# A change to a kernel

A Trainium2 kernel in raw Bass for eight cores. Each change is traced through the code before it is run; then its result is given, and at the end why.

## The inputs

From the reference program:

~~~python
kernel_name = 'mk_macaron_d1_jaxref_2048_9d6e54'
def setup_inputs(seed: int = 0):
    np.random.seed(seed)
    _w = jnp.asarray
    def _L0_attn_setup():
        import jax, jax.numpy as jnp
        import numpy as np
        EPS = 1.1920929e-07
        def _rms(x):
            return x * jax.lax.rsqrt(jnp.mean(x * x, axis=-1, keepdims=True) + EPS)
        key = jax.random.key(seed)
        k0, k1, k2, k3 = jax.random.split(key, 4)
        B, S, D, DFF = (4, 2048, 2048, 8192)
        x = jax.random.normal(k0, (B, S, D), dtype=jnp.float32)
        w_qkv = jax.random.normal(k1, (3 * D, D), dtype=jnp.float32) * 0.02
        w_swiglu = jax.random.normal(k2, (2 * DFF, D), dtype=jnp.float32) * 0.02
        w_out = jax.random.normal(k3, (D, DFF), dtype=jnp.float32) * 0.02
        return {'x': x, 'w_qkv': w_qkv, 'w_swiglu': w_swiglu, 'w_out': w_out}
    _L0_attn_in = _L0_attn_setup()
    def _L0_ffn_setup():
        import jax, jax.numpy as jnp
        import numpy as np
        NUM_EXPERTS_PER_TOK = 2
        key = jax.random.key(seed)
        k1, k2, k3, k4 = jax.random.split(key, 4)
        B, S, D, O, E = (4, 2048, 2048, 2048, 8)
        x = jax.random.normal(k1, (B, S, D), dtype=jnp.float32)
        gate_w = jax.random.normal(k2, (E, D), dtype=jnp.float32) * (1.0 / np.sqrt(D))
        expert_w = jax.random.normal(k3, (E, O, D), dtype=jnp.float32) * (1.0 / np.sqrt(D))
        expert_b = jax.random.normal(k4, (E, O), dtype=jnp.float32) * 0.01
        return {'x': x, 'gate_w': gate_w, 'expert_w': expert_w, 'expert_b': expert_b}
    _L0_ffn_in = _L0_ffn_setup()
    _d = {
        "L0_attn_x": _L0_attn_in["x"],
        "L0_attn_w_qkv": _L0_attn_in["w_qkv"],
        "L0_attn_w_swiglu": _L0_attn_in["w_swiglu"],
        "L0_attn_w_out": _L0_attn_in["w_out"],
        "L0_ffn_gate_w": _L0_ffn_in["gate_w"],
        "L0_ffn_expert_w": _L0_ffn_in["expert_w"],
        "L0_ffn_expert_b": _L0_ffn_in["expert_b"],
    }
    _x0 = _d["L0_attn_x"]
    _d["L0_attn_x"] = jax.random.normal(jax.random.fold_in(jax.random.key(seed), 1), (8, 2048, 2048), dtype=_x0.dtype)
    del _x0
    return _d
~~~

## The kernel

This version passes the check below. Parts that the changes do not touch are left out, as marked.

~~~python
import numpy as np
import ml_dtypes
import concourse.bass as bass
import concourse.mybir as mybir
from concourse.bass_utils import run_bass_kernel_spmd
from contextlib import ExitStack
F32 = mybir.dt.float32
BF16 = mybir.dt.bfloat16
I32 = mybir.dt.int32
AF = mybir.ActivationFunctionType
ALU = mybir.AluOpType
AX = mybir.AxisListType
S = 2048
DM = 2048
DFF = 8192
NE = 8
NT = S // 128
ND = DM // 128
HALF = S // 2
NTH = NT // 2
EPS_RMS = 1.1920929e-07
EPS_LN = 1e-5
N_CORES = 8
ROW_BYTES = 8192
SB_BASE = 20448
SB_LIMIT = 229344
NBLK = 39
NEVEN = 20
MINB = 1
NQ = 16
WROW = 32768 // NQ
SKIP = 1 << 20
CREV, CTHR, CTOK = 0, 8, 24
CPOS = CTOK + NT
CODD = CPOS + NBLK
CVTH = CODD + NBLK
CSLOT = CVTH + NBLK
CQ = CSLOT + NBLK
CPART = CQ + NQ
CP16 = CPART + 1
NCST = CP16 + 1
def route_constants():
    p = np.arange(128, dtype=np.float32)[:, None]
    cst = np.zeros((128, NCST), np.float32)
    cst[:, CREV:CREV + 8] = 8.0 - np.arange(8)
    cst[:, CTHR:CTHR + 16] = 128.0 * np.arange(16)
    cst[:, CTOK:CTOK + NT] = 128.0 * np.arange(NT) + p
    step = np.arange(NBLK)
    cst[:, CPOS:CPOS + NBLK] = np.where(step % 2 == 0, step // 2, -1 - step // 2)
    cst[:, CODD:CODD + NBLK] = step % 2
    cst[:, CVTH:CVTH + NBLK] = np.where(step % 2 == 0, 0, NEVEN)
    cst[:, CSLOT:CSLOT + NBLK] = step + float(NBLK) * p
    cst[:, CQ:CQ + NQ] = np.arange(NQ)
    cst[:, CPART:CPART + 1] = p
    cst[:, CP16:CP16 + 1] = float(NQ) * p
    tail = np.zeros((128, NBLK, 4), np.int32)
    tail[:, :, 0] = S + np.arange(128)[:, None]
    tail[:, :, 1] = np.array([-1.0], np.float32).view(np.int32)[0]
    return cst, tail.reshape(128, NBLK * 4)
class Sem:
    __slots__ = ("h", "n")
    def __init__(self, nc, name):
        self.h = nc.alloc_semaphore(name)
        self.n = 0
    def inc(self, instr, k=1):
        instr.then_inc(self.h, k)
        self.n += k
        return instr
def build_program():
    nc = bass.Bass("TRN2", target_bir_lowering=False)
    d = nc.dram_tensor
    x_in = d("x", [S, DM], F32, kind="ExternalInput").ap()
    wqkvT_p2 = d("wqkvT_p2", [48, 128, DM], F32, kind="ExternalInput").ap()
    wuT_blk = d("wuT_blk", [64, 128, DM], F32, kind="ExternalInput").ap()
    wgT_blk = d("wgT_blk", [64, 128, DM], F32, kind="ExternalInput").ap()
    wout_blk = d("wout_blk", [4, 4, 128, 16 * 512], F32, kind="ExternalInput").ap()
    gateT = d("gateT", [DM, NE], F32, kind="ExternalInput").ap()
    expb = d("expb", [NE, DM], F32, kind="ExternalInput").ap()
    wexp_dram = d("wexp_d", [NE * 128 * NQ, WROW], F32, kind="ExternalInput").ap()
    y_out = d("y", [S, DM], F32, kind="ExternalOutput").ap()
    xs = d("xs", [S, DM], F32, kind="Internal").ap()
    def xsp(row):
        return xs, row
    scr_r = d("scr_r", [2, NT, 128], F32, kind="Internal").ap()
    qkv_dram = d("qkvd", [3 * DM, S], F32, kind="Internal").ap()
    c_ident_bf = nc.inline_tensor(np.eye(128, dtype=ml_dtypes.bfloat16), "c_ib").ap()
    c_ident_f = nc.inline_tensor(np.eye(128, dtype=np.float32), "c_if").ap()
    c_eps = nc.inline_tensor(
        np.tile(np.array([[EPS_LN, EPS_RMS, 1e-6, 0.0]], dtype=np.float32), (128, 1)),
        "c_eps").ap()
    cst_np, tail_np = route_constants()
    c_cst = nc.inline_tensor(cst_np, "c_cst").ap()
    c_tail = nc.inline_tensor(tail_np, "c_tail").ap()
    c_tri = nc.inline_tensor(np.triu(np.ones((128, 128)), 1).astype(ml_dtypes.bfloat16), "c_tri").ap()
    def at(name, shape, dtype, offset):
        offset += SB_BASE
        per = int(np.prod(shape[1:])) * mybir.dt.size(dtype)
        assert offset + per <= SB_LIMIT, f"sbuf overflow {name}: {offset + per}"
        return nc.alloc_sbuf_tensor_at(name, list(shape), dtype, offset=offset)
    o = [0]
    def nxt(name, shape, dtype):
        per = int(np.prod(shape[1:])) * mybir.dt.size(dtype)
        off = (o[0] + 31) // 32 * 32
        t = at(name, shape, dtype, off)
        o[0] = off + per
        return t
    ident_bf = nxt("ident_bf", [128, 128], BF16)
    ident_f = nxt("ident_f", [128, 128], F32)
    ones1_f = nxt("ones1_f", [1, 128], F32)
    gateT_bf = nxt("gateT_bf", [128, ND * NE], BF16)
    expb_bf = nxt("expb_bf", [128, DM], BF16)
    tri_bf = nxt("tri_bf", [128, 128], BF16)
    ones_bf = nxt("ones_bf", [128, 128], BF16)
    cst = nxt("cst", [128, NCST], F32)
    zeros = nxt("zeros", [128, HALF], F32)
    ceps = nxt("ceps", [128, 4], F32)
    assert o[0] <= 12288, o[0]
    o[0] = 12288
    lnsc = nxt("lnsc", [128, 48], F32)
    rq_all = nxt("rq_all", [128, NT], F32)
    rk_all = nxt("rk_all", [128, NT], F32)
    rqkT = nxt("rqkT", [NT, 128], F32)
    ln_tm_off = (o[0] + 31) // 32 * 32
    ln_tm = nxt("ln_tm", [128, DM], BF16)
    o[0] += 8192
    rqh_row = at("rqh_row", [1, HALF], F32, ln_tm_off)
    rkh_row = at("rkh_row", [1, HALF], F32, ln_tm_off + 4096)
    stats_all = nxt("stats_all", [128, NT * 8 * 6], F32)
    rkb = nxt("rkb", [128, HALF], F32)
    assert o[0] <= 49152, o[0]
    R1, R2, R2B, R3 = 49152, 114688, 147456, 180224
    yT = at("yT", [128, ND * S], BF16, R1)
    lnT = at("lnT", [128, ND * S], BF16, R2)
    h_sg = at("h_sg", [128, 16 * HALF], BF16, R2)
    wob = [at(f"wob{i}", [128, 16 * 512], BF16, R2B + i * 16384) for i in range(2)]
    wst = [at(f"wst{i}", [128, ND * 128], BF16, R3 + i * 4096) for i in range(2)]
    at1 = at("at1", [128, HALF], F32, R3 + 8192)
    at2 = at("at2", [128, HALF], F32, R3 + 12288)
    at3 = at("at3", [128, HALF], F32, R3 + 16384)
    at4 = at("at4", [128, HALF], F32, R3 + 20480)
    rqb = at("rqb", [128, HALF], F32, R3 + 24576)
    silu_t = at("silu_t", [128, HALF], F32, ln_tm_off)
    tmpout = [at(f"tmpout{i}", [128, 512], F32, ln_tm_off + 4096 + i * 2048)
              for i in range(4)]
    qkv_sb = [at(f"qkvsb{i}", [128, DM], F32, R3 + 8192 + i * 8192) for i in range(2)]
    accq = at("accq", [128, DM], F32, R1)
    acck = at("acck", [128, DM], F32, R1 + 8192)
    sq_t = at("sq_t", [128, DM], F32, R1 + 16384)
    ones_col = at("ones_col", [128, 1], F32, R1 + 24576)
    sk_row = at("sk_row", [1, DM], F32, R1 + 24608)
    vstrip = [at(f"vstrip{i}", [128, 512], F32, ln_tm_off + 8192 + i * 2048)
              for i in range(2)]
    ctx = ExitStack()
    pb = [ctx.enter_context(nc.psum_tensor(f"pb{i}", [128, 512], F32)) for i in range(8)]
    def pbf(i):
        return pb[i][:].bitcast(BF16)
    sems = {}
    def S_(name):
        if name not in sems:
            sems[name] = Sem(nc, "s_" + name)
        return sems[name]
    s_x = S_("x")
    s_pe = S_("pe")
    s_ve = S_("ve")
    s_se = S_("se")
    s_ev = S_("ev")
    s_ev2 = S_("ev2")
    s_sp = S_("sp")
    s_ad = S_("ad")
    s_od = S_("od")
    s_slq = [S_("slq0"), S_("slq1"), S_("slq2"), S_("slq3")]
    s_xl2 = [S_("xl2a"), S_("xl2b"), S_("xl2c"), S_("xl2d")]
    spill_q = [[], [], [], []]
    spill_all = []
    last_tr = [None]
    s_rr = S_("rr")
    adp_sems = [S_("adp0"), S_("adp1"), S_("adp2"), S_("adp3")]
    wsets = {}
    for nm in ("A", "B", "C", "D"):
        wsets[nm] = {"ld": [S_("wl" + nm + "0"), S_("wl" + nm + "1")], "i": 0, "done": []}
    def w_stream(g, setname, buf_list, src_ap):
        ws = wsets[setname]
        i = ws["i"]
        buf = buf_list[i % 2]
        if ws.get("pre"):
            sem, val = ws["pre"].pop(0)
            g.wait_ge(sem.h, val)
        if i >= 2:
            sem, val = ws["done"][i - 2]
            g.wait_ge(sem.h, val)
        ws["ld"][i % 2].inc(g.dma_start(
            out=buf[:], in_=src_ap, max_dma_last_dim=ROW_BYTES), 16)
        ws["i"] = i + 1
        return buf
    def vedge(v, instr):
        s_ve.inc(instr)
        v.wait_ge(s_ve.h, s_ve.n)
    def sedge(e, instr):
        s_se.inc(instr)
        e.wait_ge(s_se.h, s_se.n)
    blk_ctx = nc.Block()
    blk = blk_ctx.__enter__()
    s_bar = S_("bar")
    bar_n = [0]
    def barrier():
        bar_n[0] += 1
        tgt = 5 * bar_n[0]
        for ename in ("sync", "tensor", "vector", "scalar", "gpsimd"):
            def _f(e, tgt=tgt):
                e.drain()
                e.nop().then_inc(s_bar.h, 1)
                e.wait_ge(s_bar.h, tgt)
            getattr(blk, ename)(_f)
    s_cg = S_("cg")
    @blk.vector
    def _(v):
        v.memset(ones1_f[:], 1.0)
        s_ve.inc(v.memset(zeros[:], 0.0))
        s_ve.inc(v.memset(expb_bf[:], 0.0))
        s_ve.inc(v.memset(ones_bf[:], 1.0))
    @blk.sync
    def _(sy):
        s_x.inc(sy.dma_start(out=ident_bf[:], in_=c_ident_bf[:]), 16)
        s_x.inc(sy.dma_start(out=ceps[:], in_=c_eps[:]), 16)
        s_x.inc(sy.dma_start(out=ident_f[:], in_=c_ident_f[:]), 16)
        s_x.inc(sy.dma_start(out=cst[:], in_=c_cst[:]), 16)
        s_x.inc(sy.dma_start(out=tri_bf[:], in_=c_tri[:]), 16)
        sy.wait_ge(s_x.h, s_x.n)
    @blk.gpsimd
    def _(g):
        s_cg.inc(g.dma_start(out=gateT_bf[:].rearrange("p (c e) -> p c e", e=NE),
                             in_=gateT.rearrange("(c p) e -> p c e", p=128)), 16)
        g.wait_ge(s_ve.h, 2)
        s_cg.inc(g.dma_start(out=expb_bf[0:NE, :], in_=expb), 16)
        g.wait_ge(s_cg.h, s_cg.n)
    barrier()
    s_lnt = S_("lnt")
    ln2_tm = [at(f"ln2tm{i}", [128, DM], BF16, R3 + i * 4096) for i in range(2)]
    a1f32 = [at(f"a1f{i}", [128, DM], F32, R3 + 8192 + i * 8192) for i in range(2)]
    def emit_ln_stats(srcs, sb, pre_wait=()):
        n = len(srcs)
        L = lnsc
        @blk.vector
        def _(v):
            for s_, n_ in pre_wait:
                v.wait_ge(s_.h, n_)
            for ci in range(n):
                for i in range(4):
                    ins = v.bn_stats(stats_all[:, (sb + ci) * 24 + i * 6:
                                               (sb + ci) * 24 + (i + 1) * 6],
                                     srcs[ci][:, i * 512:(i + 1) * 512])
            vedge(v, ins)
            for ci in range(n):
                ins = v.bn_aggr(L[:, 2 * (sb + ci):2 * (sb + ci) + 2],
                                stats_all[:, (sb + ci) * 24:(sb + ci) * 24 + 24])
            vedge(v, ins)
    def emit_ln_batch(srcs, dst_lnT, col_of, rms_fold, accum_rows=None,
                      sb=0, prev_tr=None, pre_wait=(), skip_stats=False,
                      src_ready=None):
        n = len(srcs)
        L = lnsc
        mean_str = L[:, 2 * sb:2 * (sb + n):2]
        var_str = L[:, 2 * sb + 1:2 * (sb + n):2]
        rsd = L[:, 16 + sb:16 + sb + n]
        scl = L[:, 24 + sb:24 + sb + n]
        bia = L[:, 32 + sb:32 + sb + n]
        tmp = L[:, 40 + sb:40 + sb + n]
        if not skip_stats:
            emit_ln_stats(srcs, sb, pre_wait=pre_wait)
        @blk.scalar
        def _(e):
            e.wait_ge(s_ve.h, s_ve.n)
            sedge(e, e.activation(rsd, var_str, AF.Ln, bias=ceps[:, 0:1]))
            sedge(e, e.activation(rsd, rsd, AF.Exp, scale=-0.5))
        if rms_fold:
            @blk.vector
            def _(v):
                v.wait_ge(s_se.h, s_se.n)
                vedge(v, v.tensor_tensor(tmp, rsd, rsd, op=ALU.mult))
                vedge(v, v.tensor_tensor(tmp, var_str, tmp, op=ALU.mult))
            @blk.scalar
            def _(e):
                e.wait_ge(s_ve.h, s_ve.n)
                sedge(e, e.activation(tmp, tmp, AF.Ln, bias=ceps[:, 1:2]))
                sedge(e, e.activation(tmp, tmp, AF.Exp, scale=-0.5))
        @blk.vector
        def _(v):
            v.wait_ge(s_se.h, s_se.n)
            if rms_fold:
                vedge(v, v.tensor_tensor(scl, rsd, tmp, op=ALU.mult))
            else:
                vedge(v, v.tensor_copy(scl, rsd))
            ins = v.scalar_tensor_tensor(bia, mean_str, -1.0, scl,
                                         op0=ALU.mult, op1=ALU.mult)
            vedge(v, ins)
        affine_se = [0] * n
        affine_ve = [0] * n
        sc_ready = s_ve.n
        ad_marks = [adp_sems[0].n, adp_sems[1].n]
        width = dst_lnT.shape[1] // ND
        def emit_affine(ci):
            @blk.scalar
            def _(e):
                e.wait_ge(s_ve.h, sc_ready)
                if src_ready is not None:
                    e.wait_ge(src_ready[ci][0].h, src_ready[ci][1])
                if ci >= 2:
                    e.wait_ge(s_pe.h, tr_done[ci - 2])
                elif prev_tr is not None:
                    e.wait_ge(s_pe.h, prev_tr[ci])
                ins = e.activation(ln2_tm[ci % 2][:], srcs[ci][:], AF.Identity,
                                   bias=L[:, 32 + sb + ci:33 + sb + ci],
                                   scale=L[:, 24 + sb + ci:25 + sb + ci])
                s_se.inc(ins)
            affine_se[ci] = s_se.n
            if accum_rows is not None:
                @blk.vector
                def _(v):
                    if src_ready is not None:
                        v.wait_ge(src_ready[ci][0].h, src_ready[ci][1])
                    v.wait_ge(adp_sems[ci % 2].h, ad_marks[ci % 2])
                    ins = v.tensor_scalar(a1f32[ci % 2][:], srcs[ci][:],
                                          L[:, 24 + sb + ci:25 + sb + ci],
                                          L[:, 32 + sb + ci:33 + sb + ci],
                                          op0=ALU.mult, op1=ALU.add)
                    vedge(v, ins)
            affine_ve[ci] = s_ve.n
        tr_done = [0] * n
        emit_affine(0)
        for ci in range(n):
            col = col_of(ci)
            @blk.tensor
            def _(t):
                t.wait_ge(s_se.h, affine_se[ci])
                t.wait_ge(s_lnt.h, s_lnt.n)
                for h8 in range(2):
                    bank = 6 + h8
                    for i in range(8):
                        dt = h8 * 8 + i
                        ins = t.transpose(pbf(bank)[:, i * 128:(i + 1) * 128],
                                          ln2_tm[ci % 2][:, dt * 128:(dt + 1) * 128],
                                          ident_bf[:])
                    s_pe.inc(ins)
            tr_done[ci] = s_pe.n
            if accum_rows is not None:
                @blk.gpsimd
                def _(g):
                    g.wait_ge(s_ve.h, affine_ve[ci])
                    tgt_, r_ = xsp(accum_rows + ci * 128)
                    ins = g.dma_start(out=tgt_[r_:r_ + 128, :],
                                      in_=a1f32[ci % 2][:], accum_op=ALU.add)
                    adp_sems[ci % 2].inc(ins, 16)
                ad_marks[ci % 2] = adp_sems[ci % 2].n
            if ci + 1 < n:
                emit_affine(ci + 1)
            @blk.vector
            def _(v):
                for h8 in range(2):
                    v.wait_ge(s_pe.h, tr_done[ci] - 1 + h8)
                    bank = 6 + h8
                    src = pbf(bank)[:, 0:1024].rearrange("p (b i) -> p b i", b=8)
                    dsts = dst_lnT[:].rearrange("p (dt w) -> p dt w", dt=ND)[
                        :, h8 * 8:(h8 + 1) * 8, col:col + 128]
                    ins = v.tensor_copy(dsts, src)
                s_lnt.inc(ins)
                v.wait_ge(s_lnt.h, s_lnt.n)
        emit_ln_batch.last_affine = list(zip(affine_se, affine_ve))
        return tr_done
    MOE = 12288
    W_OFF = MOE
    YSB_OFF = W_OFF + 131072
    XROW_OFF = YSB_OFF + 16384
    XGT_OFF = XROW_OFF + 3 * 4096
    SEL_OFF = XGT_OFF + 8192
    WIDX_OFF = SEL_OFF + NBLK * 256
    SM_OFF = WIDX_OFF + NBLK * NQ * 4
    wexp = [at(f"wexp{i}", [128, 32768], BF16, W_OFF + i * 65536) for i in range(2)]
    ysb = [at(f"ysb{i}", [128, DM], F32, YSB_OFF + i * 8192) for i in range(2)]
    xrow = [at(f"xrow{i}", [128, DM], BF16, XROW_OFF + i * 4096) for i in range(3)]
    xgT = [at(f"xgT{i}", [128, DM], BF16, XGT_OFF + i * 4096) for i in range(2)]
    selT = at("selT", [128, NBLK * 128], BF16, SEL_OFF)
    widx = at("widx", [128, NBLK * NQ], I32, WIDX_OFF)
    xst = [at(f"xst{i}", [128, DM], F32, YSB_OFF + i * 8192) for i in range(3)]
    lnTc = [at(f"lnTc{i}", [128, DM], BF16, XGT_OFF + i * 4096) for i in range(2)]
    lnc = [at(f"lnc{i}", [128, DM], BF16, SEL_OFF + i * 4096) for i in range(3)]
    lnd = d("lnd", [S + 128, DM], BF16, kind="Internal").ap()
    lst = d("lst", [128 * NBLK, 4], I32, kind="Internal").ap()
    sm = [SM_OFF]
    def small(name, n, dtype):
        t = at(name, [128, n], dtype, sm[0])
        sm[0] += (n * mybir.dt.size(dtype) + 31) // 32 * 32
        return t
    bst = [small(f"bst{i}", 24, F32) for i in range(2)]
    mv = small("mv", 2 * NT, F32)
    rs = small("rs", NT, F32)
    nbias = small("nbias", NT, F32)
    nmean = small("nmean", NT, F32)
    lg = small("lg", 128, F32)
    lg2 = small("lg2", 128, F32)
    eqm = small("eqm", 128, F32)
    oh1 = small("oh1", 128, F32)
    oh2 = small("oh2", 128, F32)
    mx1 = small("mx1", NT, F32)
    mx2 = small("mx2", NT, F32)
    fr1 = small("fr1", NT, F32)
    fr2 = small("fr2", NT, F32)
    gex = small("gex", NT, F32)
    gw1 = small("gw1", NT, F32)
    gw2 = small("gw2", NT, F32)
    hotb = small("hotb", 128, BF16)
    totc = small("totc", 128, F32)
    cumc = small("cumc", 128, F32)
    exc = small("exc", 128, F32)
    cnt = small("cnt", NE, F32)
    cmp16 = small("cmp16", 128, F32)
    nbk = small("nbk", NE, F32)
    bend = small("bend", NE, F32)
    offe = small("offe", NE, F32)
    slv = small("slv", 128, F32)
    slf = small("slf", 2 * NT, F32)
    sli = small("sli", 2 * NT, I32)
    cmpg = small("cmpg", NBLK * NE, F32)
    eob = small("eob", NBLK, F32)
    posb = small("posb", NBLK, F32)
    use_e = small("use_e", NBLK, F32)
    new_e = small("new_e", NBLK, F32)
    uend = small("uend", 1, F32)
    sblk = small("sblk", 2 * NT, F32)
    sodd = small("sodd", 2 * NT, F32)
    sloc = small("sloc", 2 * NT, F32)
    wbase = small("wbase", NBLK, F32)
    slq = small("slq", 2 * NT, I32)
    tails = small("tails", 4 * NT, F32)
    metas = small("metas", 4 * NBLK, F32)
    gateb = small("gateb", NBLK, F32)
    assert sm[0] + SB_BASE <= SB_LIMIT, sm[0]
    def v3(t, n, dtype=None):
        return t[:].rearrange("p (a b) -> p a b", b=n)
    def emit_moe(tag, src, dst):
        s_xl = [S_(f"{tag}xl{i}") for i in range(3)]
        s_sto = [S_(f"{tag}sto{i}") for i in range(3)]
        s_tail = S_(tag + "tail")
        s_stat = S_(tag + "stat")
        s_rs = S_(tag + "rs")
        s_ln = S_(tag + "ln")
        s_tp = S_(tag + "tp")
        s_tcp = S_(tag + "tcp")
        s_lg = S_(tag + "lg")
        s_d = S_(tag + "d")
        s_hot = S_(tag + "hot")
        s_gx = S_(tag + "gx")
        s_ge = S_(tag + "ge")
        s_pre = S_(tag + "pre")
        s_slot = S_(tag + "slot")
        s_route = S_(tag + "route")
        s_sc = S_(tag + "sc")
        s_lst = [S_(f"{tag}lst{i}") for i in range(3)]
        s_pad = S_(tag + "pad")
        s_met = S_(tag + "met")
        s_xr = [S_(f"{tag}xr{i}") for i in range(3)]
        s_bt = S_(tag + "bt")
        s_xg = S_(tag + "xg")
        s_mm = S_(tag + "mm")
        s_meta = S_(tag + "meta")
        s_ea = S_(tag + "ea")
        s_ed = S_(tag + "ed")
        s_sa = [S_(f"{tag}sa{i}") for i in range(2)]
        s_w01 = [S_(f"{tag}wp{i}") for i in range(4)] + [S_(f"{tag}wq{i}") for i in range(4)]
        s_w = [[S_(f"{tag}w{i}_{j}") for j in range(4)] for i in range(2)]
        def mm_count(b):
            return 4 * (b + 1)
        @blk.sync
        def _(sy):
            s_tail.inc(sy.dma_start(out=lst.rearrange("(p b) w -> p (b w)", p=128), in_=c_tail), 16)
            for c in range(NT):
                if c >= 3:
                    sy.wait_ge(s_ln.h, c - 2)
                    sy.wait_ge(s_sto[c % 3].h, 16 * (c // 3))
                s_xl[c % 3].inc(sy.dma_start(
                    out=xst[c % 3][:], in_=src[c * 128:(c + 1) * 128, :]), 16)
                if c >= 1:
                    sy.wait_ge(s_ln.h, c)
                    s_lst[(c - 1) % 3].inc(sy.dma_start(
                        out=lnd[(c - 1) * 128:c * 128, :], in_=lnc[(c - 1) % 3][:]), 16)
            sy.wait_ge(s_ln.h, NT)
            s_lst[(NT - 1) % 3].inc(sy.dma_start(
                out=lnd[S - 128:S, :], in_=lnc[(NT - 1) % 3][:]), 16)
            s_pad.inc(sy.dma_start(out=lnd[S:S + 128, :].bitcast(F32), in_=zeros[:]), 16)
            sy.wait_ge(s_sc.h, 16 * 2 * NT)
            s_met.inc(sy.dma_start(out=metas[:].bitcast(I32),
                                   in_=lst.rearrange("(p b) w -> p (b w)", p=128)), 16)
            for i in range(2):
                sy.wait_ge(s_sa[i].h, 16 * ((NBLK + 1 - i) // 2))
        @blk.scalar
        def _(e):
            for c in range(NT):
                e.wait_ge(s_xl[c % 3].h, 16 * (c // 3 + 1))
                s_sto[c % 3].inc(e.dma_start(
                    out=dst[c * 128:(c + 1) * 128, :], in_=xst[c % 3][:]), 16)
                e.wait_ge(s_stat.h, c + 1)
                s_rs.inc(e.activation(rs[:, c:c + 1], mv[:, 2 * c + 1:2 * c + 2], AF.Ln,
                                      bias=ceps[:, 0:1]))
                e.wait_ge(s_rs.h, s_rs.n)
                s_rs.inc(e.activation(rs[:, c:c + 1], rs[:, c:c + 1], AF.Exp, scale=-0.5))
                e.wait_ge(s_rs.h, s_rs.n)
                s_rs.inc(e.activation(nbias[:, c:c + 1], nmean[:, c:c + 1], AF.Copy,
                                      scale=rs[:, c:c + 1]))
                e.wait_ge(s_rs.h, s_rs.n)
                if c >= 3:
                    e.wait_ge(s_lst[c % 3].h, 16 * (c // 3))
                    e.wait_ge(s_tp.h, 2 * (c - 2))
                s_ln.inc(e.activation(lnc[c % 3][:], xst[c % 3][:],
                                      AF.Identity, bias=nbias[:, c:c + 1],
                                      scale=rs[:, c:c + 1]))
            e.wait_ge(s_gx.h, 1)
            s_ge.inc(e.activation(gex[:], gex[:], AF.Exp))
            for b in range(NBLK):
                for ot in range(2):
                    e.wait_ge(s_mm.h, 4 * b + ot + 1)
                    if b == 0 and ot == 0:
                        e.wait_ge(s_meta.h, 1)
                    if ot == 0:
                        if b >= 2:
                            e.wait_ge(s_sa[b % 2].h, 16 * (b // 2))
                    s_ea.inc(e.activation(ysb[b % 2][:, ot * 512:(ot + 1) * 512],
                                          pb[(4 * b + ot) % 6][:], AF.Copy,
                                          scale=gateb[:, b:b + 1]))
        @blk.tensor
        def _(t):
            def logits(c):
                t.wait_ge(s_tcp.h, 2 * (c + 1))
                for dt in range(ND):
                    ins = t.matmul(pb[5][:, c * 8:(c + 1) * 8],
                                   lnTc[c % 2][:, dt * 128:(dt + 1) * 128],
                                   gateT_bf[:, dt * 8:(dt + 1) * 8],
                                   start=(dt == 0), stop=(dt == ND - 1))
                s_lg_pe.inc(ins)
            s_lg_pe = S_(tag + "lgpe")
            for c in range(NT):
                t.wait_ge(s_ln.h, c + 1)
                if c >= 2:
                    t.wait_ge(s_tcp.h, 2 * (c - 1))
                for h in range(2):
                    for i in range(8):
                        dt = h * 8 + i
                        ins = t.transpose(pbf(2 * (c % 2) + h)[:, i * 128:(i + 1) * 128],
                                          lnc[c % 3][:, dt * 128:(dt + 1) * 128],
                                          ident_bf[:])
                    s_tp.inc(ins)
                if c >= 1:
                    logits(c - 1)
            logits(NT - 1)
            t.wait_ge(s_hot.h, 1)
            t.matmul(pb[4][:, 0:128], tri_bf[:], hotb[:], start=True, stop=True)
            s_pre.inc(t.matmul(pb[4][:, 128:256], ones_bf[:], hotb[:], start=True, stop=True))
            def block_transposes(b):
                t.wait_ge(s_xr[b % 3].h, 16 * (b // 3 + 1))
                if b >= 1:
                    t.wait_ge(s_xg.h, 2 * b)
                for h in range(2):
                    for i in range(8):
                        dt = h * 8 + i
                        ins = t.transpose(pbf(6 + h)[:, i * 128:(i + 1) * 128],
                                          xrow[b % 3][:, dt * 128:(dt + 1) * 128],
                                          ident_bf[:])
                    s_bt.inc(ins)
            block_transposes(0)
            t.wait_ge(s_route.h, 1)
            for b in range(NBLK):
                t.wait_ge(s_xg.h, 2 * (b + 1))
                wbuf = wexp[b % 2]
                for ot in range(4):
                    i = 4 * b + ot
                    if b < 2:
                        t.wait_ge(s_w01[4 * b + ot].h, 16)
                    else:
                        t.wait_ge(s_w[b % 2][ot].h, 4 * NQ * (b // 2))
                    if i >= 6:
                        bb, oo = divmod(i - 6, 4)
# ... lines 580 to 594 left out
        def _(v):
            def after(ins):
                s_d.inc(ins)
                v.wait_ge(s_d.h, s_d.n)
            def copy_chunk(c):
                for h in range(2):
                    v.wait_ge(s_tp.h, 2 * c + h + 1)
                    s_tcp.inc(v.tensor_copy(lnTc[c % 2][:, h * 1024:(h + 1) * 1024],
                                            pbf(2 * (c % 2) + h)[:, 0:1024]))
# ... lines 604 to 624 left out
            def bc(t):
                return t[:].unsqueeze(2).to_broadcast([128, NT, 8])
# ... lines 627 to 709 left out
            after(v.tensor_scalar(use_e[:], use_e[:], -float(SKIP), float(SKIP),
                                  op0=ALU.mult, op1=ALU.add))
            after(v.tensor_scalar(wbase[:], eob[:], 128.0 * NQ, cst[:, CP16:CP16 + 1],
                                  op0=ALU.mult, op1=ALU.add))
            after(v.tensor_tensor(use_e[:], use_e[:], wbase[:], op=ALU.add))
            s_route.inc(v.tensor_tensor(
                v3(widx, NQ), use_e[:].unsqueeze(2).to_broadcast([128, NBLK, NQ]),
                cst[:, CQ:CQ + NQ].unsqueeze(1).to_broadcast([128, NBLK, NQ]), op=ALU.add))
            v.wait_ge(s_met.h, 16)
            met_3 = v3(metas, 4)
# ... lines 720 to 746 left out
        def _(g):
            row_cap = g.to_reg(NBLK * 128 - 1)
            tok_cap = g.to_reg(S - 1)
            lnd_cap = g.to_reg(S + 127)
            wrow_cap = g.to_reg(NE * 128 * NQ - 1)
            tok_i = v3(metas, 4).bitcast(I32)
            g.wait_ge(s_ln.h, 6)
            for par, ex in ((0, 0), (1, NE - 1)):
                for q in range(4):
                    s_w01[4 * par + q].inc(g.dma_start(
                        out=wexp[par][:, q * 8192:(q + 1) * 8192],
                        in_=wexp_dram[ex * 128 * NQ:(ex + 1) * 128 * NQ, :].rearrange(
                            "(p q) w -> p (q w)", q=NQ)[:, q * 8192:(q + 1) * 8192],
                        max_dma_last_dim=ROW_BYTES), 16)
            g.wait_ge(s_slot.h, 1)
# ... lines 762 to 774 left out
            def gather_rows(b):
                if b >= 3:
                    g.wait_ge(s_bt.h, 2 * (b - 2))
                s_xr[b % 3].inc(g.indirect_dma_start(
                    out=xrow[b % 3][:], out_offset=None, in_=lnd,
                    in_offset=bass.IndirectOffsetOnAxis(ap=tok_i[:, b, 0:1], axis=0),
                    bounds_check=lnd_cap, oob_is_err=True), 16)
            def add_rows(b):
                g.wait_ge(s_ea.h, 2 * (b + 1))
                g.wait_ge(s_ed.h, 2 * (b + 1))
                if b >= 1:
                    g.wait_ge(s_sa[(b - 1) % 2].h, 16 * ((b - 1) // 2 + 1))
                s_sa[b % 2].inc(g.indirect_dma_start(
                    out=dst, out_offset=bass.IndirectOffsetOnAxis(ap=tok_i[:, b, 0:1], axis=0),
                    in_=ysb[b % 2][:], in_offset=None,
                    bounds_check=tok_cap, oob_is_err=False, compute_op=ALU.add), 16)
# ... lines 791 to 793 left out
            for b in range(NBLK):
                for ot in range(4):
                    g.wait_ge(s_mm.h, 4 * b + ot + 1)
                    if b + 2 < NBLK:
                        for q in range(ot * NQ // 4, (ot + 1) * NQ // 4):
                            col = (b + 2) * NQ + q
                            s_w[b % 2][ot].inc(g.indirect_dma_start(
                                out=wexp[b % 2][:, q * WROW:(q + 1) * WROW], out_offset=None,
# ... lines 802 to 859 left out
    def a3_chain(half, fc, v_in_at2=False):
        SUBW = 512
# ... lines 862 to 901 left out
        def _(v):
            for s in range(2):
                v.wait_ge(s_qld2[s].h, qld[s])
                m_d1[s] = mv(v.tensor_tensor(at1[:, cs[s]], at1[:, cs[s]],
                                             rkb[:, cs[s]], op=ALU.mult))
                m_d3[s] = mv(v.tensor_tensor(at3[:, cs[s]], at3[:, cs[s]],
                                             rqb[:, cs[s]], op=ALU.mult))
        @blk.scalar
        def _(e):
            for s in range(2):
                e.wait_ge(s_ve.h, m_d1[s])
                m_s1[s] = ms(e.activation(at1[:, cs[s]], at1[:, cs[s]], AF.Exp))
                e.wait_ge(s_ve.h, m_d3[s])
                mtmp = ms(e.activation(at3[:, cs[s]], at3[:, cs[s]], AF.Exp,
                                       scale=-1.0))
                e.wait_ge(s_se.h, mtmp)
                m_s3[s] = ms(e.activation(at3[:, cs[s]], at3[:, cs[s]],
                                          AF.Ln, bias=1.0))
# ... lines 920 to 939 left out
        def _(e):
            for s in range(2):
                e.wait_ge(s_ve.h, m_c4[s])
                m_s4[s] = ms(e.activation(at4[:, cs[s]], at4[:, cs[s]],
                                          AF.Ln, bias=ceps[:, 2:3]))
# ... lines 945 to 961 left out
        def _(e):
            for s in range(2):
                e.wait_ge(s_ve.h, m_d5[s])
                m_s5[s] = ms(e.activation(at3[:, cs[s]], at3[:, cs[s]],
                                          AF.Exp, scale=-1.0))
        @blk.vector
        def _(v):
            for s in range(2):
                v.wait_ge(s_se.h, m_s5[s])
                v.wait_ge(s_ve.h, m_c6[s])
                m_d7[s] = mv(v.tensor_tensor(
                    yT[:, fc * S + half * HALF + s * SUBW:
                       fc * S + half * HALF + (s + 1) * SUBW],
                    at1[:, cs[s]], at3[:, cs[s]], op=ALU.mult))
# ... lines 976 to 980 left out
        def _(sy):
            sy.wait_ge(s_rr.h, s_rr.n)
            flat0 = scr_r[0].rearrange("a b -> (a b)").unsqueeze(0)
            flat1 = scr_r[1].rearrange("a b -> (a b)").unsqueeze(0)
            sy.dma_start(out=rqh_row[:], in_=flat0[:, half * HALF:(half + 1) * HALF])\
                .then_inc(s_x.h, 16)
            s_x.n += 16
            sy.dma_start(out=rkh_row[:], in_=flat1[:, half * HALF:(half + 1) * HALF])\
                .then_inc(s_x.h, 16)
            s_x.n += 16
# ... lines 991 to 1006 left out
        def _(v):
            v.wait_ge(s_pe.h, s_pe.n)
            v.tensor_copy(rqb[:, 0:512], pb[0][:])
            v.tensor_copy(rqb[:, 512:1024], pb[1][:])
            v.tensor_copy(rkb[:, 0:512], pb[2][:])
            ins = v.tensor_copy(rkb[:, 512:1024], pb[3][:])
            s_ev.inc(ins)
            v.wait_ge(s_ev.h, s_ev.n)
# ... lines 1015 to 1022 left out
        def _(v):
            for sp_ in adp_sems:
                v.wait_ge(sp_.h, sp_.n)
            v.memset(accq[:], 0.0)
            v.memset(acck[:], 0.0)
            v.memset(ones_col[:], 1.0)
            v.memset(carry_kv, 0.0)
            vedge(v, v.memset(carry_w, 0.0))
        def qkv_chunk(i, jc, do_sq):
            @blk.gpsimd
            def _(g):
                w_stream(g, "C", wst, wqkvT_p2[jc])
# ... lines 1035 to 1059 left out
                def _(v):
                    v.wait_ge(s_qw[i % 2].h, s_qw[i % 2].n)
                    for ni in range(4):
                        v.wait_ge(s_pe.h, pe_b + ni + 1)
                        ins = v.tensor_copy(qkv_sb[i % 2][:, ni * 512:(ni + 1) * 512],
                                            pb[banks[ni]][:])
                        s_ev.inc(ins)
                    v.wait_ge(s_ev.h, s_ev.n)
                ev_t = s_ev.n
                @blk.sync
                def _(sy):
                    sy.wait_ge(s_ev.h, ev_t)
                    ins = sy.dma_start(out=qkv_dram[jc * 128:(jc + 1) * 128, :],
                                       in_=qkv_sb[i % 2][:])
                    s_qw[i % 2].inc(ins, 16)
                @blk.scalar
                def _(e):
                    e.wait_ge(s_ev.h, ev_t)
                    e.wait_ge(s_ve.h, s_ve.n)
                    sedge(e, e.activation(sq_t[:], qkv_sb[i % 2][:], AF.Square))
                @blk.vector
                def _(v):
                    v.wait_ge(s_se.h, s_se.n)
                    vedge(v, v.tensor_tensor(do_sq, do_sq, sq_t[:], op=ALU.add))
# ... lines 1084 to 1087 left out
                def _(e):
                    for s_, n_ in part1_qw:
                        e.wait_ge(s_.h, n_)
                    for ni in range(2):
                        e.wait_ge(s_ve.h, d6w[ni])
                        e.wait_ge(s_pe.h, pe_b + ni + 1)
                        ins = e.activation(at2[:, ni * 512:(ni + 1) * 512],
                                           pb[banks[ni]][:], AF.Copy)
                        s_ev2.inc(ins)
                        ev_at2[ni] = s_ev2.n
                @blk.scalar
                def _(e):
                    e.wait_ge(s_pe.h, pe_b + 3)
                    e.wait_ge(qw_now[0][0].h, qw_now[0][1])
                    ins = e.activation(vstrip[0][:], pb[banks[2]][:], AF.Copy)
                    s_ev2.inc(ins)
                ev2_t = s_ev2.n
                @blk.vector
                def _(v):
                    v.wait_ge(s_pe.h, pe_b + 4)
                    v.wait_ge(qw_now[1][0].h, qw_now[1][1])
                    ins = v.tensor_copy(vstrip[1][:], pb[banks[3]][:])
                    s_ev.inc(ins)
                ev_t = s_ev.n
                @blk.sync
                def _(sy):
                    sy.wait_ge(s_ev2.h, ev2_t)
                    sy.wait_ge(s_ev.h, ev_t)
                    ins = sy.dma_start(
                        out=qkv_dram[jc * 128:(jc + 1) * 128, HALF:HALF + 512],
                        in_=vstrip[0][:])
                    s_qw[0].inc(ins, 16)
                    ins = sy.dma_start(
                        out=qkv_dram[jc * 128:(jc + 1) * 128, HALF + 512:S],
                        in_=vstrip[1][:])
                    s_qw[1].inc(ins, 16)
# ... lines 1124 to 1135 left out
        def _(t):
            t.wait_ge(s_ve.h, s_ve.n)
            t.wait_ge(s_ev.h, s_ev.n)
            t.wait_ge(s_ev2.h, s_ev2.n)
            t.wait_ge(s_se.h, s_se.n)
            for w_, acc in ((0, accq), (1, acck)):
                for ni in range(4):
                    ins = t.matmul(pb[w_ * 4 + ni][0:1, :], ones_col[:],
                                   acc[:, ni * 512:(ni + 1) * 512],
                                   start=True, stop=True)
                    s_pe.inc(ins)
# ... lines 1147 to 1162 left out
        def _(sy):
            sy.wait_ge(s_se.h, se_t)
            sy.dma_start(out=scr_r[0].rearrange("b c -> (b c)").unsqueeze(0),
                         in_=sq_t[0:1, 0:DM]).then_inc(s_rr.h, 16)
            s_rr.n += 16
            ins = sy.dma_start(out=scr_r[1].rearrange("b c -> (b c)").unsqueeze(0),
                               in_=sk_row[0:1, 0:DM])
            s_rr.inc(ins, 16)
# ... lines 1171 to 1182 left out
    def emit_a3h1_hook(mi):
        a3_chain(1, mi)
        if mi == ND - 1:
            a3_done_ve[1] = s_ve.n
            yT_ready_ve[1] = s_ve.n
# ... lines 1188 to 1198 left out
        def flush_one():
            if pending:
                pending.pop(0)()
# ... lines 1202 to 1214 left out
                        def _(g):
                            w_stream(g, "C", wst,
                                     src_blk[m])
# ... lines 1218 to 1248 left out
                    def _(e):
                        e.wait_ge(s_pe.h, pe_g)
                        e.wait_ge(s_swh.h, swh_base + mi)
                        e.activation(silu_t[:, 0:512], pb[bg[0]][:], AF.Silu)
                        sedge(e, e.activation(silu_t[:, 512:1024], pb[bg[1]][:], AF.Silu))
                    @blk.vector
                    def _(v):
                        v.wait_ge(s_se.h, s_se.n)
                        v.wait_ge(s_pe.h, pe_u)
                        col = mi * HALF
                        v.tensor_tensor(h_sg[:, col:col + 512], pb[bu[0]][:],
                                        silu_t[:, 0:512], op=ALU.mult)
                        ins = v.tensor_tensor(h_sg[:, col + 512:col + 1024], pb[bu[1]][:],
                                              silu_t[:, 512:1024], op=ALU.mult)
                        s_swh.inc(ins)
                        v.wait_ge(s_swh.h, s_swh.n)
# ... lines 1265 to 1269 left out
                    def _(g):
                        if nD_blocks[0] < 2:
                            for sp_ in s_qw:
                                g.wait_ge(sp_.h, sp_.n)
                            g.wait_ge(s_ve.h, a3_done_ve[0])
                        nD_blocks[0] += 1
                        w_stream(g, "D", wob,
                                 wout_blk[sg, oq])
# ... lines 1278 to 1306 left out
                    def _(v):
                        for tc in range(NTH):
                            j = tc % 4
                            v.wait_ge(s_pe.h, pe_base + tc + 1)
                            if j in tm_need:
                                p_, cnt = tm_need[j]
                                v.wait_ge(s_adp[p_].h, cnt * 16)
                            ins = v.tensor_copy(tmpout[j][:], pb[6 + tc % 2][:])
                            s_opv.inc(ins)
                            planned[j] += 1
                            tm_need[j] = (j, planned[j])
                    def mk_accum(opv_base=opv_base, half=half, sg=sg, oq=oq):
                        def emit():
                            @blk.gpsimd
                            def _(g):
                                for tc in range(NTH):
                                    g.wait_ge(s_opv.h, opv_base + tc + 1)
                                    tgt_, r_ = xsp(half * HALF + tc * 128)
                                    ins = g.dma_start(
                                        out=tgt_[r_:r_ + 128,
                                                 oq * 512:(oq + 1) * 512],
                                        in_=tmpout[tc % 4][:], accum_op=ALU.add)
                                    s_adp[tc % 4].inc(ins, 16)
# ... lines 1330 to 1339 left out
    def _(sy):
        for s_ in adp_sems:
            sy.wait_ge(s_.h, s_.n)
# ... lines 1343 to 1347 left out
def np_split_inputs(inputs):
# ... lines 1349 to 1355 left out
    def col_tiles(w, n):
        k = w.shape[1] // 128
        return np.ascontiguousarray(
            w.reshape(n, 128, k, 128).transpose(0, 3, 2, 1)).reshape(n, 128, k * 128)
    shared = {
# ... lines 1361 to 1367 left out
        "wexp_d": np.ascontiguousarray(
            exp_w.reshape(NE, 4, 512, 16, 128).transpose(0, 4, 1, 3, 2)).reshape(NE * 128 * NQ, WROW),
    }
    return [dict(shared, x=np.ascontiguousarray(x[c])) for c in range(N_CORES)]
def kernel(**inputs):
    in_maps = np_split_inputs(inputs)
    nc = build_program()
    res = run_bass_kernel_spmd(nc, in_maps, core_ids=list(range(N_CORES)))
    return np.stack([np.asarray(r["y"], dtype=np.float32) for r in res.results], axis=0)
~~~

## The check

Each version is built for the chip and then run in the instruction-level simulator with its race detector on. The run must end, and the outputs must be finite and agree with the reference within bounds. A version can fail by a data race, a semaphore race, a deadlock, NaN or inf, wrong values, a read of memory that it has not written, or a refusal by the build. The simulator fills memory that was never written with NaN and refuses most reads of bytes that still belong to an earlier tile.

## Change 1, to the kernel above

~~~diff
--- before.py
+++ after.py
@@ -27,7 +27,7 @@
 NBLK = 39
 NEVEN = 20
 MINB = 1
-NQ = 16
+NQ = 4
 WROW = 32768 // NQ
 SKIP = 1 << 20
 CREV, CTHR, CTOK = 0, 8, 24
~~~

### Trace

1. The diff has one hunk: `NQ = 16` becomes `NQ = 4`. It reaches `WROW` (2048 to 8192), `CPART`, `CP16`, `NCST`, the `cst` contents, the shapes of `wexp_dram` and its host array, `widx`, `SM_OFF` and every `small(...)` tensor after it, the expert-load loop, and the wait `4 * NQ * (b // 2)`.

2. Constant table. `CQ` itself keeps its column, `cst[:, CQ:CQ + NQ]` becomes 0..3, `CPART` moves to CQ+4 and `CP16` to CQ+5, holding `float(NQ) * p` = 4p. All columns are addressed by name, so the printed uses follow. `cst` shrinks by 48 bytes and the bound of 12288 still holds.

3. Weight rows. `wexp_dram` is [8*128*4, 8192] = [4096, 8192], and the host reshape gives the same. Flat order is unchanged. The row index is eob*512 + 4p + q, at most 7*512 + 508 + 3 = 4095, which equals `wrow_cap`. A skipped block adds 2^20 and lies beyond the cap. fp32 still holds these integers exactly. The initial loads view `(p q) w -> p (q w)` with q=4: 32768 columns per partition, four slices of 8192. That closes.

4. Weight semaphores. `range(ot * NQ // 4, (ot + 1) * NQ // 4)` gives one q per ot: 0, 1, 2, 3. One DMA increments by 16. For b=2 the tensor wait is 4*4*1 = 16, for b=4 it is 32, for b=38 it is 304 after 19 loads. The counts match. Slice q covers columns q*8192 to (q+1)*8192, the same quarter that ot used before with four slices of 2048. That closes too.

5. SBUF layout, relative to `SB_BASE`. MOE=12288, YSB_OFF=143360, XROW_OFF=159744, XGT_OFF=172032, SEL_OFF=180224, WIDX_OFF=180224+39*256=190208. Formerly SM_OFF was 190208+2496=192704. Now it is 190208+39*4*4=190832. The total shrinks, so the limit assertion holds. The new base is a multiple of 16 only, but every element there has 4 or 2 bytes, and the Trainium skill asks for element alignment.

6. Does anything else rely on the old extent? `lnc = [at(f"lnc{i}", [128, DM], BF16, SEL_OFF + i * 4096) for i in range(3)]` lies over `selT` and `widx`. Three buffers of 4096 bytes end at 180224+12288=192512. Formerly 192512 was below 192704, leaving 192 bytes spare. Now SM_OFF=190832 is 1680 bytes inside lnc[2], which spans 188416 to 192512.

7. Which tensors lie there? From 190832: bst0 96 bytes, bst1 96, mv 128, rs 64, nbias 64, nmean 64 (512 in all), then lg 512, lg2 512, and the first 144 bytes of eqm. So lnc[2] covers all the LayerNorm statistics. `at` asserts only the upper limit, and the kernel aliases buffers by address everywhere, so this assertion does not reject it.

8. Trips of the chunk loop. c=0 and c=1 write lnc[0] and lnc[1], both clear of the small tensors. At c=2 ScalarE runs `s_ln.inc(e.activation(lnc[c % 3][:], xst[c % 3][:], ...` into lnc[2], across bst, mv, rs, nbias and nmean, while taking its bias and scale from nbias and rs inside that same output. Middle trip c=5 and last such trip c=14 repeat this.

9. Is VectorE ordered against those accesses? The bodies that write bst, mv and nmean are in lines left out, but ScalarE reads `mv` and `nmean` after `s_stat >= c+1`, so another engine fills them for each chunk. Chunk 3 loads into xst[0] once `s_ln >= 2` and its store finishes, which can precede the chunk 2 activation's end. Afterwards lnc[2] is read by the PE transposes, which wait `s_ln >= 3`, and by the store `lnd[(c - 1) * 128:c * 128, :]`, whose completion `s_lst[2]` is printed as awaited by ScalarE at c=5. ScalarE itself at c=3 writes `rs[:, 3:4]` and `nbias[:, 3:4]` with no wait on that store: its `s_lst` wait comes after them and is for slot 0. Thus the DMA read of lnc[2] and ScalarE's rs write touch the same bytes with nothing ordering them. This holds from printed lines alone.

10. The stale contents would also give garbage columns in `lnd` and the logits, wrong values or possibly NaN, but these come after the race. Weight indexing and counts were clean. The forecast is a data race around lnc[2] and the statistics tensors, at chunks 2 and 3 of the MoE prologue.

Verdict before the run: it fails with a data race (chance of passing: 3 in 100).

### Result

The version was refused by the build.

~~~text
AssertionError: SBUF tensor bst0_157 offset=211280 not aligned to 32
  line 1374, in kernel: nc = build_program()
  line 393, in build_program: bst = [small(f"bst{i}", 24, F32) for i in range(2)]
  line 390, in small: t = at(name, [128, n], dtype, sm[0])
  line 99, in at: return nc.alloc_sbuf_tensor_at(name, list(shape), dtype, offset=offset)
~~~

## Trying a fix

The message refuses `bst0` at absolute offset 211280, which is not a multiple of 32. `SM_OFF = WIDX_OFF + NBLK * NQ * 4` gives 190208 + 39*4*4 = 190832, and `SB_BASE` adds 20448. `small` rounds only the sizes, so its base must already be aligned; with `NQ = 16` it was 192704. The hunk `NQ = 4` sets this off, and step 5 of the trace wrongly took a multiple of 16 to be enough. Rounding 190832 to 190848 would still leave the small tensors inside `lnc[2]`, which ends at SEL_OFF + 3*4096 = 192512, the overlap of steps 6 and 7. A repair has to supply both a 32-byte base and room past `lnc[2]`; the `SM_OFF` line serves every small tensor at once.

~~~diff
--- before.py
+++ after.py
@@ -374,5 +374,5 @@
     SEL_OFF = XGT_OFF + 8192
     WIDX_OFF = SEL_OFF + NBLK * 256
-    SM_OFF = WIDX_OFF + NBLK * NQ * 4
+    SM_OFF = max((WIDX_OFF + NBLK * NQ * 4 + 31) // 32 * 32, SEL_OFF + 3 * 4096)
     wexp = [at(f"wexp{i}", [128, 32768], BF16, W_OFF + i * 65536) for i in range(2)]
     ysb = [at(f"ysb{i}", [128, DM], F32, YSB_OFF + i * 8192) for i in range(2)]
~~~

The maximum of 190848 and 192512 is 192512, and 192512 + 20448 = 212960 is a multiple of 32. The small tensors start where `lnc[2]` ends, 192 bytes below their old base, so the upper limit holds. `widx` ends at 190832. What remains is the left-out part of the weight gather: each indexed row is now 8192 fp32 elements, 32 KiB, which the build might refuse, or a left-out line might assume 16 slices. The printed counts and indices close, so passing is likely. Chance of passing: 84 in 100.

The patched version passed the check.

The run confirms that the base 192512 passes the build and that `NQ = 4` passes the whole check, the left-out gather lines included; the patched version was not run on a chip. The patch cures the fault for the check, adds no wait and keeps the change whole. The first term of the `max` was not tested alone, so the overlap as a fault of its own is not proven.

## Why change 1 failed

The deciding rule comes from the message: as `at` calls it here, the allocator takes an SBUF tensor only at a multiple of 32, which is stricter than the element alignment that the Trainium skill's SBUF page asks of an operand. Before the change `widx` took 39*16*4 = 2496 = 78*32 bytes, so the unrounded `SM_OFF` kept the alignment of `WIDX_OFF` by the choice of `NQ` alone.

On a chip. The build refuses this version, so no program exists and nothing reaches a chip.

The trace in hindsight. Step 5 went wrong. It noted "a multiple of 16 only" and dismissed it with element alignment, as if a rule for operand addresses were the only rule for `alloc_sbuf_tensor_at`.

The printed code hinted otherwise: `nxt` rounds with `off = (o[0] + 31) // 32 * 32`, and `small` advances by `// 32 * 32`, which keeps offsets aligned only when its base is. Step 7 considered only the upper-limit assertion in `at`, not the allocator call beneath it.

The arithmetic of the overlap in steps 6 and 7 holds: `lnc[2]` spans 188416 to 192512 and covers 1680 bytes from the new base, `rs` and `nbias` among them. The race forecast from it was never run, since the build stops earlier; it remains likely. Step 9 goes too far where it says that this holds from printed lines alone: ScalarE's write of `rs[:, 3:4]` also follows its wait on `s_stat`, and the VectorE lines that raise that semaphore are left out. The patched version does not have the overlap, because its `max` starts the small tensors where `lnc[2]` ends.

To carry over. When a changed constant sizes a buffer that sets the base of hand-placed SBUF tensors, reduce the new absolute offset modulo 32 as the allocator requires here, and check separately that no aliased buffer in use at the same time as those tensors reaches past that base.
